# A change to a kernel

A Trainium2 kernel in Tile for eight cores. Each change is traced through the code before it is run; then its result is given, and at the end why.

## The reference

~~~python
import numpy as np
import jax
import jax.numpy as jnp
def _softmax(x, axis=-1):
    return jax.nn.softmax(x, axis=axis)
def _gelu(x):
    return jax.nn.gelu(x, approximate=True)
def _silu(x):
    return jax.nn.silu(x)
def _sigmoid(x):
    return jax.nn.sigmoid(x)
def _layernorm(x, axis=-1, eps=1e-05):
    m = jnp.mean(x, axis=axis, keepdims=True)
    v = jnp.var(x, axis=axis, keepdims=True)
    return (x - m) / jnp.sqrt(v + eps)
def _scatter_add(tgt, idx, src, axis=0):
    return tgt.at[idx].add(src)
def _segment_sum(src, seg, n):
    return jax.ops.segment_sum(src, seg, n)
kernel_name = 'mk_seq_postln_d1_jaxref_r8_63142f'
def setup_float32(seed: int=0):
    np.random.seed(seed)
    _w = jnp.asarray
    def _L0_attn_setup():
        import jax, jax.numpy as jnp
        import numpy as np
        import math
        N_HEAD = 16
        N_EMBD = 128
        HEAD_D = N_EMBD // N_HEAD
        BASE = 1250
        def rope(Y):
            d = Y.shape[-1]
            t = Y.shape[-2]
            theta = BASE ** (-2.0 * jnp.arange(d // 2, dtype=Y.dtype) / d)
            theta2 = jnp.concatenate([theta, theta], axis=0)
            pos = jnp.arange(1, t + 1, dtype=Y.dtype)
            C = pos[:, None] * theta2[None, :]
            cos, sin = (jnp.cos(C), jnp.sin(C))
            Y2 = jnp.concatenate([-Y[..., d // 2:], Y[..., :d // 2]], axis=-1)
            return Y * cos + Y2 * sin
        key = jax.random.key(0)
        ks = jax.random.split(key, 9)
        s = 0.02
        x = jax.random.normal(ks[0], (4, 256, N_EMBD), dtype=jnp.float32)
        Wq = jax.random.normal(ks[1], (N_EMBD, N_EMBD), dtype=jnp.float32) * s
        bq = jnp.zeros((N_EMBD,), dtype=jnp.float32)
        Wk = jax.random.normal(ks[2], (N_EMBD, N_EMBD), dtype=jnp.float32) * s
        bk = jnp.zeros((N_EMBD,), dtype=jnp.float32)
        Wv = jax.random.normal(ks[3], (N_EMBD, N_EMBD), dtype=jnp.float32) * s
        bv = jnp.zeros((N_EMBD,), dtype=jnp.float32)
        Wo = jax.random.normal(ks[4], (N_EMBD, N_EMBD), dtype=jnp.float32) * s
        bo = jnp.zeros((N_EMBD,), dtype=jnp.float32)
        return {'x': x, 'Wq': Wq, 'bq': bq, 'Wk': Wk, 'bk': bk, 'Wv': Wv, 'bv': bv, 'Wo': Wo, 'bo': bo}
    _L0_attn_in = _L0_attn_setup()
    def _L0_ffn_setup():
        import jax, jax.numpy as jnp
        import numpy as np
        key = jax.random.key(0)
        k1, k2, k3 = jax.random.split(key, 3)
        B, S, D, E, H = (4, 256, 128, 8, 128)
        x = jax.random.normal(k1, (B, S, D), dtype=jnp.float32)
        Wg = jax.random.normal(k2, (D, E), dtype=jnp.float32) / np.sqrt(D)
        We = jax.random.normal(k3, (E, D, H), dtype=jnp.float32) / np.sqrt(D)
        be = jnp.zeros((E, H), dtype=jnp.float32)
        return {'x': x, 'Wg': Wg, 'We': We, 'be': be}
    _L0_ffn_in = _L0_ffn_setup()
    _d = {'L0_attn_x': _L0_attn_in['x'], 'L0_attn_Wq': _L0_attn_in['Wq'], 'L0_attn_bq': _L0_attn_in['bq'], 'L0_attn_Wk': _L0_attn_in['Wk'], 'L0_attn_bk': _L0_attn_in['bk'], 'L0_attn_Wv': _L0_attn_in['Wv'], 'L0_attn_bv': _L0_attn_in['bv'], 'L0_attn_Wo': _L0_attn_in['Wo'], 'L0_attn_bo': _L0_attn_in['bo'], 'L0_ffn_Wg': _L0_ffn_in['Wg'], 'L0_ffn_We': _L0_ffn_in['We'], 'L0_ffn_be': _L0_ffn_in['be']}
    _x0 = _d['L0_attn_x']
    _d['L0_attn_x'] = jax.random.normal(jax.random.fold_in(jax.random.key(0), 1), (16, 512, 128), dtype=_x0.dtype)
    del _x0
    return _d
def reference_float32(L0_attn_x, L0_attn_Wq, L0_attn_bq, L0_attn_Wk, L0_attn_bk, L0_attn_Wv, L0_attn_bv, L0_attn_Wo, L0_attn_bo, L0_ffn_Wg, L0_ffn_We, L0_ffn_be):
    def _L0_attn_ref(x, Wq, bq, Wk, bk, Wv, bv, Wo, bo):
        import jax, jax.numpy as jnp
        import numpy as np
        import math
        N_HEAD = 16
        N_EMBD = 128
        HEAD_D = N_EMBD // N_HEAD
        BASE = 1250
        def rope(Y):
            d = Y.shape[-1]
            t = Y.shape[-2]
            theta = BASE ** (-2.0 * jnp.arange(d // 2, dtype=Y.dtype) / d)
            theta2 = jnp.concatenate([theta, theta], axis=0)
            pos = jnp.arange(1, t + 1, dtype=Y.dtype)
            C = pos[:, None] * theta2[None, :]
            cos, sin = (jnp.cos(C), jnp.sin(C))
            Y2 = jnp.concatenate([-Y[..., d // 2:], Y[..., :d // 2]], axis=-1)
            return Y * cos + Y2 * sin
        b, t, _ = x.shape
        def split_heads(y):
            return y.reshape(b, t, N_HEAD, HEAD_D).transpose(0, 2, 1, 3)
        q = split_heads(x @ Wq.T + bq)
        k = split_heads(x @ Wk.T + bk)
        v = split_heads(x @ Wv.T + bv)
        q, k = (rope(q), rope(k))
        scale = math.sqrt(HEAD_D)
        att = jnp.einsum('bhqd,bhkd->bhqk', q, k) / scale
        mask = jnp.tril(jnp.ones((t, t), dtype=bool))
        att = jnp.where(mask, att, -jnp.inf)
        att = jax.nn.softmax(att, axis=-1)
        y = jnp.einsum('bhqk,bhkd->bhqd', att, v)
        y = y.transpose(0, 2, 1, 3).reshape(b, t, N_EMBD)
        return y @ Wo.T + bo
    def _L0_ffn_ref(x, Wg, We, be):
        import jax, jax.numpy as jnp
        import numpy as np
        B, S, D = x.shape
        E = Wg.shape[1]
        T = B * S
        xf = x.reshape(T, D)
        gates = jax.nn.softmax(xf @ Wg, axis=-1)
        top_g, top_i = jax.lax.top_k(gates, 2)
        top_g = top_g / jnp.sum(top_g, axis=-1, keepdims=True)
        tok = jnp.arange(T)
        dispatch = jnp.zeros((E, T), dtype=gates.dtype)
        for i in range(2):
            dispatch = dispatch.at[top_i[:, i], tok].add(top_g[:, i])
        y = jnp.einsum('td,edh->eth', xf, We) + be[:, None, :]
        out = jnp.einsum('et,eth->th', dispatch, y)
        return out.reshape(B, S, -1)
    x = L0_attn_x
    x = _layernorm(x + _L0_attn_ref(x, L0_attn_Wq, L0_attn_bq, L0_attn_Wk, L0_attn_bk, L0_attn_Wv, L0_attn_bv, L0_attn_Wo, L0_attn_bo), axis=-1)
    x = _layernorm(x + _L0_ffn_ref(x, L0_ffn_Wg, L0_ffn_We, L0_ffn_be), axis=-1)
    return x
_drawn_inputs = setup_float32
def setup_float32(seed=0):
    import zlib
    import numpy as np
    out = dict(_drawn_inputs(seed))
    spreads = {'L0_attn_bq': (0.0, 0.8),
     'L0_attn_bk': (0.0, 0.8),
     'L0_attn_bv': (0.0, 0.1),
     'L0_attn_bo': (0.0, 0.1),
     'L0_ffn_be': (0.0, 0.1)}
    factors = {'L0_attn_Wq': 8.0, 'L0_attn_Wk': 5.692}
    for name, (base, spread) in spreads.items():
        noise = np.random.default_rng([zlib.crc32(name.encode()), seed]).standard_normal(out[name].shape)
        drawn = base * np.exp(spread * noise) if base else spread * noise
        out[name] = jnp.asarray(drawn.astype(out[name].dtype))
    for name, factor in factors.items():
        out[name] = (out[name] * factor).astype(out[name].dtype)
    return out
def setup_inputs():
    return {k: jnp.asarray(v).astype(jnp.bfloat16) for k, v in setup_float32(0).items()}
def reference(**inputs):
    out = reference_float32(**{k: v.astype(jnp.float32) for k, v in inputs.items()})
    return jax.tree.map(lambda v: v.astype(jnp.bfloat16), out)
~~~

## The kernel

This version passes the check below. Parts that the changes do not touch are left out, as marked.

~~~python
import numpy as np
import ml_dtypes
from collections import deque
from contextlib import ExitStack
import concourse.bass as bass
from concourse import mybir
BF = mybir.dt.bfloat16
F32 = mybir.dt.float32
AF = mybir.ActivationFunctionType
OP = mybir.AluOpType
AX = mybir.AxisListType
ET = mybir.EngineType
bf16 = ml_dtypes.bfloat16
def input_shard_spec():
    return {"L0_attn_x": (("core_a", "core_b", "hbm"), None, None)}
def _consts():
    c = {}
    I = np.eye(128, dtype=np.float32)
    R = np.zeros((128, 128), np.float32)
    for h in range(16):
        for d in range(8):
            if d < 4:
                R[h * 8 + d + 4, h * 8 + d] = -1.0
            else:
                R[h * 8 + d - 4, h * 8 + d] = 1.0
    C = I - 1.0 / 128
    row0 = np.zeros((128, 128), np.float32)
    row0[0] = 1.0
    c["mats"] = np.concatenate([I, R], 1).astype(bf16)
    c["mats2"] = np.concatenate([C, np.zeros((128, 16)), row0], 1).astype(bf16)
    theta = 1250.0 ** (-2.0 * np.arange(4) / 8)
    pos = np.arange(1, 513)
    ang = theta[:, None].astype(np.float32) * pos[None, :].astype(np.float32)
    cos = np.tile(np.cos(ang), (32, 1))
    sin = np.tile(np.sin(ang), (32, 1))
    s = 1 / np.sqrt(8.0)
    cs = np.stack([cos * s, sin * s, cos, sin], 1).astype(bf16)
    c["cs"] = np.stack([cs[:, :, :256], cs[:, :, 256:]], 0)
    km = np.zeros((128, 16), np.float32)
    for p in range(128):
        km[p, p // 8] = 1
    c["km"] = km
    return c
def kernel(tc, ins, outs):
    nc = tc.nc
    K = _consts()
    x, out = ins["L0_attn_x"], outs[0]
    d_mats = nc.inline_tensor(K["mats"], name="c_mats")
    d_mats2 = nc.inline_tensor(K["mats2"], name="c_mats2")
    d_cs = nc.inline_tensor(K["cs"], name="c_cs")
    d_km = nc.inline_tensor(K["km"], name="c_km")
    W = {k: ins["L0_attn_" + k] for k in ("Wq", "Wk", "Wv", "Wo", "bq", "bk", "bv", "bo")}
    with ExitStack() as es:
        cp = es.enter_context(tc.sbuf_pool(name="const", bufs=1))
# ... lines 55 to 57 left out
        M_BUFS = {"m": 2, "l": 1, "s": 2}
        LO, HI = 1e-30, 1e30
        U = [(0, 0, (0, 1)), (0, 1, (0, 1)), (1, 0, (0, 1)), (1, 1, (0,)), (1, 1, (1,))]
# ... lines 61 to 64 left out
        mats = cp.tile([128, 256], BF, name="mats")
        ident, rotm = mats[:, 0:128], mats[:, 128:256]
        M = cp.tile([128, 272], BF, name="M")
        cen, row0 = M[:, 0:128], M[:, 144:272]
        xsA = cp.tile([128, 4, 2, 128], BF, name="xsA")
        xs = [xsA[:, u] for u in range(4)]
        w_sb = {k: cp.tile([128, 128], BF, name="w" + k) for k in ("Wq", "Wk", "Wv", "Wo")}
        cs = [cp.tile([128, 4, 256], BF, name=f"cs{i}") for i in range(2)]
        km = cp.tile([128, 16], F32, name="km")
        we = cp.tile([128, 8, 128], BF, name="we")
        bcol = {k: cp.tile([128, 1], BF, name="c" + k) for k in ("bq", "bk", "bv", "bo")}
        beS = cp.tile([128, 2, 128], BF, name="beS")
        def ldx(eng, u):
            eng.dma_start(out=xs[u], in_=x[u // 2, (u % 2) * 256:(u % 2) * 256 + 256].rearrange("(t p) d -> p t d", p=128))
        def ldb(eng, k):
            eng.dma_start(out=bcol[k][:], in_=W[k].rearrange("(p o) -> p o", o=1))
        nc.sync.dma_start(out=mats[:], in_=d_mats[:, :])
        nc.scalar.dma_start(out=w_sb["Wq"][:], in_=W["Wq"][:, :])
        ldx(nc.sync, 0)
        nc.scalar.dma_start(out=w_sb["Wk"][:], in_=W["Wk"][:, :])
        ldb(nc.sync, "bq")
        ldb(nc.scalar, "bk")
        nc.scalar.preload_act_table_set("natural_log_exp_and_others")
        nc.sync.dma_start(out=cs[0][:], in_=d_cs[0])
        nc.sync.dma_start(out=km[:], in_=d_km[:, :])
        nc.sync.dma_start(out=w_sb["Wv"][:], in_=W["Wv"][:, :])
        ldx(nc.sync, 1)
        nc.sync.dma_start(out=cs[1][:], in_=d_cs[1])
        ldx(nc.sync, 2)
        ldx(nc.sync, 3)
        nc.sync.dma_start(out=M[:], in_=d_mats2[:, :])
        nc.sync.dma_start(out=M[:, 128:136], in_=ins["L0_ffn_Wg"][:, :])
        nc.sync.dma_start(out=w_sb["Wo"][:], in_=W["Wo"][:, :])
        ldb(nc.sync, "bv")
        ldb(nc.sync, "bo")
        xall = cp.tile([128, 8, 1024], BF, name="xall")
        rsA = cp.tile([128, 8, 16], F32, name="rsA")
        fl = cp.tile([128, 8], F32, name="fl")
        flall = cp.tile([128, 8, 8], F32, name="flall")
        nc.gpsimd.memzero(fl[:])
        va = [cp.tile([128, 2, 16, 9], BF, name=f"va{u}") for u in range(4)]
        kM = [cp.tile([128, 16, 256], BF, name=f"kM{u}") for u in range(4)]
        epsc = cp.tile([128, 2], F32, name="epsc")
        onesm = cp.tile([128, 512], BF, name="onesm")
        nc.vector.memset(onesm[:], 1.0)
        nc.vector.memset(epsc[:, 0:1], 1e-5)
        nc.vector.memset(epsc[:, 1:2], 1e-10)
        nc.gpsimd.memset(va[0][:], 1.0)
        nc.gpsimd.memzero(kM[2][:])
        nc.gpsimd.memset(va[2][:], 1.0)
        nc.gpsimd.memset(va[1][:], 1.0)
        nc.gpsimd.memset(va[3][:], 1.0)
        nc.gpsimd.dma_start(out=we[:], in_=ins["L0_ffn_We"].rearrange("e d h -> d e h"))
        nc.gpsimd.memzero(beS[:])
        for i in range(2):
            nc.gpsimd.dma_start(out=beS[8 * i:8 * i + 8, i, :], in_=ins["L0_ffn_be"][:, :])
        dr = es.enter_context(tc.tile_pool(name="dram", bufs=1, space=bass.MemoryType.DRAM))
        kc = dr.tile([128, 256], BF, name="kc")
        kd = dr.tile([128, 4096], BF, name="kd")
        kd_diag = bass.AP(kd[:].tensor, kd[:].offset, [[8 * 4096 + 256, 16], [4096, 8], [1, 256]])
        d_disp = [dr.tile([16, 128], BF, name=f"d_disp{i}") for i in range(3)]
        dispB = [cp.tile([128, 16, 128], BF, name=f"dispB{i}") for i in range(3)]
        dpad = [cp.tile([128, 128], BF, name=f"dpad{i}") for i in range(5)]
        for t in dpad:
            nc.gpsimd.memzero(t[:])
        brow = cp.tile([128, 144], BF, name="brow")
        nc.gpsimd.memzero(brow[:])
        wqT = cp.tile([128, 256], BF, name="wqT")
        wkT = cp.tile([128, 256], BF, name="wkT")
        wvT = cp.tile([128, 128], BF, name="wvT")
        woM = cp.tile([128, 144], BF, name="woM")
        brot = cp.tile([128, 2], F32, name="brot")
        bres = cp.tile([128, 1], F32, name="bres")
        xT = [cp.tile([128, 256], BF, name=f"xT{u}") for u in range(4)]
        qT = [cp.tile([128, 256], BF, name=f"qT{u}") for u in range(4)]
        oT = [cp.tile([128, 256], BF, name=f"oT{i}") for i in range(4)]
        res = [cp.tile([128, 2, 128], BF, name=f"res{i}") for i in range(4)]
        every = [cp.tile([128, 8, 256], BF, name=f"every{i}") for i in range(4)]
        def mk(u, heads, kb):
            b, H, qts = U[u]
            qs = [q for q in qts if 2 * H + q >= kb]
            w = 128 * len(qs)
            n = 1024 // w
            return [(u, [(h, kb, i * w, w) for i, h in enumerate(heads[g:g + n])]) for g in range(0, len(heads), n)]
        lo, hi = list(range(8)), list(range(8, 16))
        S = []
        for u, hd, kbs in ((0, lo, (0, 1)), (0, hi, (0, 1)), (1, lo, (0, 1)), (2, lo, (0, 1)), (2, hi, (0, 1)),
                           (1, hi, (0, 1)), (1, lo, (2, 3)), (1, hi, (2, 3)),
                           (3, lo, (2, 0, 1)), (3, hi, (2, 0, 1)), (4, lo, (3, 0, 1, 2)), (4, hi, (3, 0, 1, 2))):
            for kb in kbs:
                S += mk(u, hd, kb)
        clk = {"PE": 1.7, "ACT": 0.0, "DVE": 3.0, "SP": 0.0, "Pool": 0.0}
        exps = [0]
        LAT = 0.22
        def free_act(t):
            return exps[0] >= len(S) and max(t, clk["ACT"]) + 1.0 < max(t, clk["DVE"]) + 0.6
        m_live = {"m": [], "l": [], "s": []}
        late = []
        have = {('q', 0), ('k', 0)}
        def mt(shape, dt=F32, nm="m", tag="m"):
            if exps[0] >= len(S) and use_s(tag):
                tag = "s"
            lv = m_live[tag]
            n = M_BUFS[tag]
            assert len(lv) < n or not lv[-n]
            lv.append(True)
            if tag == "s":
                return (tag, len(lv) - 1), ps_s.tile(shape, dt, name=nm, tag="sc")
            return (tag, len(lv) - 1), (ps_m if tag == "m" else ps_l).tile(shape, dt, name=nm, tag=tag)
        m_time = {}
        def tag_time(tag, cnt=1):
            t = 0.0
            lv = m_live[tag]
            for i in range(cnt):
                j = len(lv) + i - M_BUFS[tag]
                if j >= 0:
                    if lv[j]:
                        return None
                    t = max(t, m_time.get((tag, j), 0.0))
            return t
        def use_s(tag):
            a, b = tag_time(tag), tag_time("s")
            return a is None or (b is not None and b < a)
        def mfree(ix):
            m_live[ix[0]][ix[1]] = False
        def wprep(k, dst, n, act, tag="m"):
            ix, p = mt([128, 512], tag=tag)
            nc.tensor.matmul(p[:, :n], w_sb[k][:], mats[:, :n], start=True, stop=True)
            if act:
                nc.scalar.copy(dst[:], p[:, :n])
            else:
                nc.vector.tensor_copy(out=dst[:], in_=p[:, :n])
            mfree(ix)
        def prep_late():
# ... lines 199 to 220 left out
            mfree(ix)
            late.append(True)
        def xpose_pe(w):
            ix, p = mt([128, 2, 128], BF, "mt")
            for i in range(2):
                nc.tensor.transpose(p[:, i], xs[w][:, i], ident)
            return ix, p
        def xpose_dve(w, ixp):
            ix, p = ixp
            nc.vector.tensor_copy(out=xT[w][:], in_=p[:].rearrange("a b c -> a (b c)"))
            mfree(ix)
        def rope_mm(w, src):
            ix, p = mt([128, 2, 256])
            for r in range(2):
                nc.tensor.matmul(p[:, r], src[:, r * 128:(r + 1) * 128], xT[w][:], start=True, stop=True)
            return ix, p
        def rope_dve(w, ixp, dst, bk, bi, ci):
            ix, p = ixp
            t = wk.tile([128, 2, 256], BF, name="ropet")
            for r in range(2):
                bias = bcol[bk][:] if r == 0 else brot[:, bi:bi + 1]
                nc.vector.scalar_tensor_tensor(t[:, r], p[:, r], bias, cs[w % 2][:, ci + r], op0=OP.add, op1=OP.mult)
            nc.vector.tensor_add(dst, t[:, 0], t[:, 1])
            mfree(ix)
        kk = [cp.tile([128, 256], BF, name=f"kk{w}") for w in range(4)]
        def mask(w, h):
            nc.vector.tensor_scalar(kM[w][:, h], kk[w][:], km[:, h:h + 1], None, op0=OP.mult)
        def masks(w):
            if w == 3:
                clk["SP"] = max(clk["SP"], clk["DVE"]) + 5.5
                nc.sync.dma_start(out=kc[:], in_=kk[w][:])
                nc.sync.dma_start(out=kd_diag, in_=kc[:].rearrange("(h j) c -> h j c", j=8))
                nc.sync.dma_start(out=kM[w][:], in_=kd[:].rearrange("p (h c) -> p h c", c=256))
                return
            for h in range(16):
                if w == 2 and 4 <= h < 8:
                    mask(w, h)
                    continue
                if (w == 2 and h >= 12) or (w == 1 and h < 6):
                    pool_q.append((w, h, clk["DVE"]))
                else:
                    clk["SP"] = max(clk["SP"], clk["DVE"]) + 0.56
                    nc.sync.dma_start(out=kM[w][8 * h:8 * h + 8, h], in_=kk[w][8 * h:8 * h + 8, :])
        pool_q = []
        def pool_dmas(t_end):
            while pool_q and max(clk["Pool"], pool_q[0][2]) + 0.5 <= t_end:
                w, h, t = pool_q.pop(0)
                clk["Pool"] = max(clk["Pool"], t) + 0.5
                nc.gpsimd.dma_start(out=kM[w][8 * h:8 * h + 8, h], in_=kk[w][8 * h:8 * h + 8, :])
        def v_pe(w):
            ix, p = mt([128, 2, 128])
            for kb in range(2):
                nc.tensor.matmul(p[:, kb], xT[w][:, kb * 128:(kb + 1) * 128], wvT[:], start=True, stop=True)
            return ix, p
        def v_dve(w, ixp):
            ix, p = ixp
            nc.vector.tensor_copy(out=va[w][:, :, :, 0:8], in_=p[:].rearrange("p k (h d) -> p k h d", d=8))
            mfree(ix)
        def proj_x(w):
            yield "PE", 0.14, 1
            a = xpose_pe(w)
            yield "DVE", 0.2, 0
            xpose_dve(w, a)
        def proj_q(w):
            yield "PE", 0.27, 1
            pq = rope_mm(w, wqT)
            yield "DVE", 1.1, 0
            rope_dve(w, pq, qT[w][:], "bq", 0, 0)
            have.add(("q", w))
        def proj_k(w):
            yield "PE", 0.27, 1
            pk = rope_mm(w, wkT)
            yield "DVE", 1.1 + (0.8 if w == 2 else 0), 0
            rope_dve(w, pk, kk[w][:], "bk", 1, 2)
            masks(w)
            have.add(("k", w))
        def proj_v(w):
            yield "PE", 0.14, 1
            a = v_pe(w)
            yield "DVE", 0.33, 0
            v_dve(w, a)
        def proj(w):
            yield from proj_x(w)
            if w == 1:
                yield from proj_q(w)
            else:
                yield from proj_k(w)
                yield from proj_q(w)
                yield from proj_v(w)
        def proj_kv(w):
            yield from proj_k(w)
            yield from proj_v(w)
        def guard():
            mm = cp.tile([128, 2], F32, name="gmm")
# ... lines 315 to 326 left out
            flm = cp.tile([128, 1], BF, name="flm")
# ... lines 328 to 334 left out
        fli = cp.tile([1, 1], mybir.dt.int32, name="fli")
        def post(u, tail=False):
# ... lines 337 to 346 left out
            on = wk.tile([128, 2, 16, 8], BF, name="on")[:, :nt]
# ... lines 348 to 368 left out
        def ffn(xTu, oTu, nt, dp, rs_t, tail=False, j=None):
            B = [128, nt, 8]
            xv = xTu.rearrange("d (p i) -> d i p", i=nt)
            ov = oTu.rearrange("d (p i) -> d i p", i=nt)
            def centre():
                ix, p = mt([128, 512])
                nc.tensor.matmul(p[:, :128 * nt], cen, xv, start=True, stop=False)
                nc.tensor.matmul(p[:, :128 * nt], woM[:, 0:128], ov, start=False, stop=True)
                return ix, p
# ... lines 378 to 388 left out
            lg = sm.tile([128, 2, 8], F32, name="lg")[:, :nt]
            st = sm.tile([128, 2, 6], F32, name="st")[:, :nt]
            mv = sm.tile([128, 2, 2], F32, name="mv")[:, :nt]
# ... lines 392 to 398 left out
            top = sm.tile([128, 2, 8], F32, name="top")[:, :nt]
            for i in range(nt):
                nc.vector.max(top[:, i], lg[:, i])
            e = sm.tile([128, 2, 8], F32, name="e")[:, :nt]
# ... lines 403 to 405 left out
            lnv = sm.tile([128, 2], F32, name="lnv")[:, :nt]
            rstd = sm.tile([128, 2], F32, name="rstd")[:, :nt]
            std = sm.tile([128, 2], F32, name="std")[:, :nt]
            nc.scalar.activation(lnv, mv[:, :, 1], AF.Ln, bias=epsc[:, 0:1])
            nc.scalar.activation(rstd, lnv, AF.Exp, scale=-0.5)
            ee = sm.tile([128, 2, 8], F32, name="ee")[:, :nt]
# ... lines 412 to 420 left out
            rcT = wk.tile([128, 256], BF, name="rcT")
# ... lines 422 to 426 left out
            def we_mm():
                i, eh = blocks.pop(0)
                ix, p = mt([128, 4, 128], tag="s" if tail else "m")
                nc.tensor.matmul(p[:], rcv[:, i], we[:, eh * 4:eh * 4 + 4], start=True, stop=True)
                pend.append((ix, p, i, eh))
# ... lines 432 to 436 left out
            em = sm.tile([128, 2, 8], F32, name="em")[:, :nt]
            den = sm.tile([128, 2], F32, name="den")[:, :nt]
# ... lines 439 to 441 left out
            rden = sm.tile([128, 2], F32, name="rden")[:, :nt]
            nc.vector.reciprocal(rden, den)
            boosts.clear() if j is None else boosts.pop(3 + j, None)
            dT = sm.tile([128, 128], BF, name="dT")
# ... lines 446 to 449 left out
            else:
                disp = sm.tile([128, 2, 8], F32, name="disp")[:, :nt]
            nc.vector.tensor_tensor(disp, em, rden.unsqueeze(2).to_broadcast(B), op=OP.mult)
            nc.vector.tensor_tensor(dp[:, 0:8 * nt].rearrange("p (a b) -> p a b", b=8), disp, std.unsqueeze(2).to_broadcast(B), op=OP.mult)
            if j is not None:
# ... lines 455 to 464 left out
                prod = wk.tile([128, 2, 8, 128], BF, name="prod")
# ... lines 466 to 481 left out
            prod = wk.tile([128, 2, 8, 128], BF, name="prod")
# ... lines 483 to 523 left out
        def ffn_end(nt, ix, acc, mv, rs_t):
            yield "DVE", 0.35 + 0.28 * nt, 0
            st2 = sm.tile([128, 2, 6], F32, name="st2")[:, :nt]
            mv2 = sm.tile([128, 2, 2], F32, name="mv2")[:, :nt]
# ... lines 528 to 531 left out
            vv = sm.tile([128, 2], F32, name="vv")[:, :nt]
            nc.vector.scalar_tensor_tensor(vv, mv[:, :, 1], 1e-5, mv2[:, :, 1], op0=OP.mult, op1=OP.add)
            early = exps[0] < len(S) - 3
            if early:
                cc2 = wk.tile([128, 2, 128], F32, name="cc2")[:, :nt]
                for i in range(nt):
                    nc.vector.tensor_scalar(cc2[:, i], acc[:, i], mv2[:, i, 0:1], None, op0=OP.subtract)
                mfree(ix)
                clk["DVE"] += 0.3 * nt
            yield "ACT", 0.43, 0
            nc.scalar.activation(vv, vv, AF.Ln, bias=epsc[:, 1:2])
            rstd2 = sm.tile([128, 2], F32, name="rstd2")[:, :nt]
            nc.scalar.activation(rstd2, vv, AF.Exp, scale=-0.5)
            yield "DVE", (0.2 if early else 0.32) * nt, 0
            for i in range(nt):
                if early:
                    nc.vector.tensor_scalar(rs_t[:, i], cc2[:, i], rstd2[:, i:i + 1], None, op0=OP.mult)
                else:
                    nc.vector.tensor_scalar(rs_t[:, i], acc[:, i], mv2[:, i, 0:1], rstd2[:, i:i + 1], op0=OP.subtract, op1=OP.mult)
            if not early:
                mfree(ix)
# ... lines 553 to 555 left out
        done_g = set()
        cnt_u = {u: 16 * len(U[u][2]) for u in range(len(U))}
        def emit_scores(n):
            u, s = S[n]
            b, H, qts = U[u]
            sc = ps_s.tile([128, 1024], F32, name="sc")
            q1 = (qts[-1] + 1) * 128
            for h, kb, c0, w in s:
                nc.tensor.matmul(sc[:, c0:c0 + w], kM[b * 2 + kb // 2][:, h, (kb % 2) * 128:(kb % 2) * 128 + 128],
                                 qT[b * 2 + H][:, q1 - w:q1], start=True, stop=True)
            return sc
        def emit_exp(n, sc):
            u, s = S[n]
            b, H, qts = U[u]
            pt = pp.tile([128, 1024], BF, name="pt")
            nc.scalar.activation(pt[:], sc[:], AF.Exp)
            pts[n] = pt
            kb, w = s[0][1], s[0][3]
            q0 = qts[-1] + 1 - w // 128
            for h, _, c0, _ in s:
                for j in range(w // 128):
                    blk[(u, q0 + j, h, kb)] = (n, c0 + 128 * j)
            if 2 * H + q0 == kb:
                v = pt[:].rearrange("p (c x) -> p c x", x=w)[:, :, 0:128]
                nc.gpsimd.affine_select(out=v, in_=v, pattern=[[0, 1024 // w], [1, 128]], compare_op=OP.is_ge,
                                        fill=0.0, base=0, channel_multiplier=-1)
            out_g = []
            for h, _, _, _ in s:
                for q in qts:
                    if (u, q, h) not in done_g and all((u, q, h, k) in blk for k in range(2 * H + q + 1)):
                        done_g.add((u, q, h))
                        out_g.append((u, q, h))
            return out_g
        def emit_pv(g, pe_end):
            u, q, h = g
            b, H, qts = U[u]
            if u not in po_t:
                po_t[u] = ps_o.tile([128, len(qts), 16, 9], F32, name="po")
# ... lines 594 to 607 left out
        def add_gen(g, prio, ready, late_gate=False):
            gens.append([prio, ready, next(g), g])
        with tc.manual_schedule(engines={ET.PE, ET.Activation, ET.DVE, ET.SP}):
            ix, p = mt([128, 512], tag="l")
# ... lines 612 to 629 left out
            tq = wk.tile([128, 2, 256], BF, name="tq")
            for r in range(2):
                bias = bcol["bq"][:] if r == 0 else brot[:, 0:1]
                nc.scalar.activation(tq[:, r], pq[:, r], AF.Identity, bias=bias)
            mfree(iq)
            rope_dve(0, pk, kk[0][:], "bk", 1, 2)
            nc.vector.tensor_tensor(tq[:], tq[:], cs[0][:, 0:2], op=OP.mult)
            nc.vector.tensor_add(qT[0][:], tq[:, 0], tq[:, 1])
            for h in (0, 1, 2):
                mask(0, h)
            nc.scalar.activation(kM[0][:, 3], kk[0][:], AF.Copy, scale=km[:, 3:4])
            scs = {0: emit_scores(0)}
            for h in (4, 5, 6, 7):
                mask(0, h)
            wprep("Wv", wvT, 128, False)
            scs[1] = emit_scores(1)
            v_dve(0, v_pe(0))
            for h in range(8, 16):
                mask(0, h)
            N = len(S)
            sc_done = {0: 0.0, 1: 0.9}
            exp_end = {}
            nexp, nsc = 0, 2
            pvq = deque()
            pv_ready = {}
            po_time = 0.0
            holder = [None]
# ... lines 657 to 659 left out
            def slot_time(k):
                t = 0.0
                for tag, cnt in (k if isinstance(k, dict) else {"m": k}).items():
                    a = tag_time(tag, cnt)
                    if nexp >= N:
                        b = tag_time("s", cnt)
                        a = b if a is None else a if b is None else min(a, b)
                    if a is None:
                        return None
                    t = max(t, a)
                return t
            while nexp < N or pvq or gens or pending:
                for p_ in list(pending):
                    if p_[0] <= max(clk["ACT"], clk["DVE"]):
                        pending.remove(p_)
                        add_gen(p_[2], p_[1], p_[0])
                if not gens and not pvq and nexp >= N and pending:
                    p_ = pending.pop(0)
                    add_gen(p_[2], p_[1], p_[0])
                cand = []
# ... lines 680 to 694 left out
                last = None
                for i, (prio, ready, req, g) in sorted(enumerate(gens), key=lambda e: e[1][0] != 1):
                    eng, dur, k = req[:3]
                    if len(req) > 3 and not req[3]:
                        continue
                    if len(req) > 4:
                        ready = max(ready, req[4])
                    t = max(clk[eng], ready)
                    if k:
                        ts = slot_time(k)
                        if ts is None:
                            continue
                        t = max(t, ts + LAT)
                    if prio == 1:
                        last = (eng, t)
                    elif last and last[0] == eng and t < last[1] < t + dur - 0.1:
                        continue
                    if eng == "PE" and sc_t is not None and t + dur > sc_t + 0.25 and t < ready + 0.8:
                        continue
                    boost = 3.0 * (prio <= 1) + boosts.get(prio, 0.0) + 2.0 * (holder[0] is g and m_live["l"][-1])
                    cand.append((t, ready - boost if eng != "ACT" else -1.0, "gen", i))
                if not cand and pending:
                    p_ = pending.pop(0)
                    add_gen(p_[2], p_[1], p_[0])
                    continue
                assert cand, (nsc, nexp, [(g_[0], g_[2]) for g_ in gens], pvq, po_free, list(po_t), have)
                t, _, kind, i = min(cand, key=lambda c: (round(c[0], 2), c[1]))
                if kind == "sc":
                    scs[nsc] = emit_scores(nsc)
                    clk["PE"] = t + 0.54
                    sc_done[nsc] = clk["PE"]
                    nsc += 1
                elif kind == "exp":
                    new = emit_exp(nexp, scs.pop(nexp))
                    clk["ACT"] = t + 0.904
                    if nexp >= 6:
                        pool_dmas(clk["ACT"] + 0.3 if nexp < 13 else 99.0)
                    exp_end[nexp] = clk["ACT"]
                    u, st_ = S[nexp]
                    kb, w = st_[0][1], st_[0][3]
                    rdy = clk["ACT"]
                    if 2 * U[u][1] + U[u][2][-1] + 1 - w // 128 == kb:
                        clk["Pool"] = max(clk["Pool"], rdy + LAT) + (1.03 if w == 128 else 0.58)
                        rdy = clk["Pool"]
                    for g in new:
                        pvq.append(g)
                        pv_ready[g] = max([rdy] + [pv_ready.get(("b",) + (g[0], g[1], g[2]), 0.0)])
                    for h, _, _, _ in st_:
                        for q in U[u][2]:
                            pv_ready[("b", u, q, h)] = max(rdy, pv_ready.get(("b", u, q, h), 0.0))
                    if nexp == 2:
                        nc.gpsimd.memzero(kM[1][:])
                        nc.sync.dma_start(out=kd[:], in_=kM[1][:].rearrange("p h c -> p (h c)"))
                    nexp += 1
                    exps[0] = nexp
                elif kind == "pv":
                    g = pvq.popleft()
                    d = 0.027 * (2 * U[g[0]][1] + g[1] + 1)
                    clk["PE"] = t + d
                    emit_pv(g, clk["PE"])
                else:
                    prio, ready, req, g = gens[i]
                    eng, dur = req[:2]
                    if eng == "PE" and len(po_free) == len(U):
                        if junk[0] is None:
                            junk[0] = ps_o.tile([128, 512], F32, name="po")
                        for _ in range(int((t - clk["PE"] - 0.1) * 0.55 / 0.27)):
                            nc.tensor.matmul(junk[0][:], onesm[:, :128], onesm[:], start=True, stop=True)
                    clk[eng] = t + dur
                    n_po = len(po_free)
                    live = [(tag, j) for tag, lv in m_live.items() for j, x_ in enumerate(lv) if x_]
                    if isinstance(req[2], dict) and "l" in req[2]:
                        holder[0] = g
                    try:
                        req = next(g)
                        gens[i][1] = req[5] if len(req) > 5 else clk[eng] + (LAT if req[0] != eng or eng == "ACT" else 0.0)
                        gens[i][2] = req
                    except StopIteration:
                        gens.pop(i)
                    for j in live:
                        if not m_live[j[0]][j[1]]:
# ... lines 776 to 779 left out
        with tc.If(safe < 128):
# ... lines 781 to 784 left out
            with tc.For_i(0, 16, 1) as bi:
                xb = cp.tile([128, 4, 128], BF, name="s_x")
                nc.sync.dma_start(out=xb[:], in_=xall[:].rearrange("p r (c f) -> p (r c) f", c=2)[:, bass.ds(bi, 1), :].rearrange("p o (t d) -> p (o t) d", d=128))
                xTb = cp.tile([128, 512], BF, name="s_xT")
                qb = cp.tile([128, 512], BF, name="s_q")
                kb_ = cp.tile([128, 512], BF, name="s_k")
                vb = cp.tile([128, 4, 128], BF, name="s_v")
                ob = cp.tile([128, 4, 128], BF, name="s_o")
                oTb = cp.tile([128, 512], BF, name="s_oT")
                kh = cp.tile([128, 512], BF, name="s_kh")
                sb = cp.tile([128, 512], F32, name="s_s")
                pb = cp.tile([128, 512], BF, name="s_p")
                pT = cp.tile([128, 128], BF, name="s_pT")
                tr = cp.tile([128, 2, 256], BF, name="s_t")
                sdp = cp.tile([128, 128], BF, name="s_dp")
                mx = cp.tile([128, 1], F32, name="s_mx")
                sm_ = cp.tile([128, 1], F32, name="s_sm")
                rs_t = [cp.tile([128, 2, 128], BF, name=f"s_r{i}") for i in range(2)]
# ... lines 803 to 808 left out
                for hf in range(2):
                    cols = slice(hf * 256, hf * 256 + 256)
                    for src, dst, bk, bi_, ci in ((wqT, qb, "bq", 0, 0), (wkT, kb_, "bk", 1, 2)):
                        ix, p = mt([128, 2, 256])
                        for r in range(2):
                            nc.tensor.matmul(p[:, r], src[:, r * 128:(r + 1) * 128], xTb[:, cols], start=True, stop=True)
                            bias = bcol[bk][:] if r == 0 else brot[:, bi_:bi_ + 1]
                            nc.vector.scalar_tensor_tensor(tr[:, r], p[:, r], bias, cs[hf][:, ci + r], op0=OP.add, op1=OP.mult)
                        nc.vector.tensor_add(dst[:, cols], tr[:, 0], tr[:, 1])
                        mfree(ix)
                for t in range(4):
                    ix, p = mt([128, 128])
                    nc.tensor.matmul(p[:], xTb[:, t * 128:(t + 1) * 128], wvT[:], start=True, stop=True)
                    nc.vector.tensor_copy(out=vb[:, t], in_=p[:])
                    mfree(ix)
                for h in range(16):
                    nc.vector.tensor_scalar(kh[:], kb_[:], km[:, h:h + 1], None, op0=OP.mult)
                    for qt in range(4):
                        n = (qt + 1) * 128
                        ix, p = mt([128, 512])
                        nc.tensor.matmul(p[:, :n], qb[:, qt * 128:n], kh[:, :n], start=True, stop=True)
                        nc.vector.tensor_copy(out=sb[:, :n], in_=p[:, :n])
                        mfree(ix)
                        nc.gpsimd.affine_select(out=sb[:, qt * 128:n], in_=sb[:, qt * 128:n], pattern=[[-1, 128]], compare_op=OP.is_ge,
                                                fill=-1e30, base=0, channel_multiplier=1)
                        nc.vector.reduce_max(mx[:], sb[:, :n], axis=AX.X)
                        nc.vector.tensor_scalar(mx[:], mx[:], -1.0, None, op0=OP.mult)
                        nc.scalar.activation(pb[:, :n], sb[:, :n], AF.Exp, bias=mx[:], accum_out=sm_[:])
                        nc.vector.reciprocal(sm_[:], sm_[:])
                        po_s = ps_o.tile([128, 8], F32, name="po")
                        for t in range(qt + 1):
                            ix, p = mt([128, 128], BF, "mt")
                            nc.tensor.transpose(p[:], pb[:, t * 128:(t + 1) * 128], ident)
                            nc.vector.tensor_copy(out=pT[:], in_=p[:])
                            mfree(ix)
                            nc.tensor.matmul(po_s[:], pT[:], vb[:, t, 8 * h:8 * h + 8], start=(t == 0), stop=(t == qt))
                        nc.vector.tensor_scalar(ob[:, qt, 8 * h:8 * h + 8], po_s[:], sm_[:], None, op0=OP.mult)
                for t in range(4):
                    ix, p = mt([128, 128], BF, "mt")
# ... lines 848 to 850 left out
                for hf in range(2):
                    cols = slice(hf * 256, hf * 256 + 256)
                    for _ in ffn(xTb[:, cols], oTb[:, cols], 2, sdp, rs_t[hf]):
                        pass
                    nc.sync.dma_start(out=out[bass.ds(bi, 1), hf * 256:hf * 256 + 256, :].rearrange("o (p i) d -> p (o i) d", i=2), in_=rs_t[hf][:])
~~~

## The check

Each version is built for the chip and then run in the instruction-level simulator with its race detector on. The run must end, and the outputs must be finite and agree with the reference within bounds. A version can fail by a data race, a semaphore race, a deadlock, NaN or inf, wrong values, a read of memory that it has not written, or a refusal by the build. The simulator fills memory that was never written with NaN and refuses most reads of bytes that still belong to an earlier tile. Tile gives a tile its slot at its first write; tiles of one tag take their slots in the order in which the code first writes them, while other ready work may be reordered; a deadlock over slots is found when the kernel is built.

## Change 1, to the kernel above

~~~diff
--- before.py
+++ after.py
@@ -36,9 +36,9 @@
     s = 1 / np.sqrt(8.0)
     cs = np.stack([cos * s, sin * s, cos, sin], 1).astype(bf16)
     c["cs"] = np.stack([cs[:, :, :256], cs[:, :, 256:]], 0)
-    km = np.zeros((128, 16), np.float32)
+    km = np.zeros((128, 8), np.float32)
     for p in range(128):
-        km[p, p // 8] = 1
+        km[p, p % 64 // 8] = 1
     c["km"] = km
     return c
 def kernel(tc, ins, outs):
@@ -70,7 +70,7 @@
         xs = [xsA[:, u] for u in range(4)]
         w_sb = {k: cp.tile([128, 128], BF, name="w" + k) for k in ("Wq", "Wk", "Wv", "Wo")}
         cs = [cp.tile([128, 4, 256], BF, name=f"cs{i}") for i in range(2)]
-        km = cp.tile([128, 16], F32, name="km")
+        km = cp.tile([128, 8], F32, name="km")
         we = cp.tile([128, 8, 128], BF, name="we")
         bcol = {k: cp.tile([128, 1], BF, name="c" + k) for k in ("bq", "bk", "bv", "bo")}
         beS = cp.tile([128, 2, 128], BF, name="beS")
@@ -103,7 +103,7 @@
         flall = cp.tile([128, 8, 8], F32, name="flall")
         nc.gpsimd.memzero(fl[:])
         va = [cp.tile([128, 2, 16, 9], BF, name=f"va{u}") for u in range(4)]
-        kM = [cp.tile([128, 16, 256], BF, name=f"kM{u}") for u in range(4)]
+        kM = [cp.tile([128, 8, 256], BF, name=f"kM{u}") for u in range(4)]
         epsc = cp.tile([128, 2], F32, name="epsc")
         onesm = cp.tile([128, 512], BF, name="onesm")
         nc.vector.memset(onesm[:], 1.0)
@@ -120,8 +120,9 @@
             nc.gpsimd.dma_start(out=beS[8 * i:8 * i + 8, i, :], in_=ins["L0_ffn_be"][:, :])
         dr = es.enter_context(tc.tile_pool(name="dram", bufs=1, space=bass.MemoryType.DRAM))
         kc = dr.tile([128, 256], BF, name="kc")
-        kd = dr.tile([128, 4096], BF, name="kd")
-        kd_diag = bass.AP(kd[:].tensor, kd[:].offset, [[8 * 4096 + 256, 16], [4096, 8], [1, 256]])
+        kd = dr.tile([128, 2048], BF, name="kd")
+        nc.sync.dma_start(out=kd[:], in_=kM[2][:].rearrange("p h c -> p (h c)"))
+        kd_diag = [bass.AP(kd[:].tensor, kd[:].offset + g * 64 * 2048, [[8 * 2048 + 256, 8], [2048, 8], [1, 256]]) for g in range(2)]
         d_disp = [dr.tile([16, 128], BF, name=f"d_disp{i}") for i in range(3)]
         dispB = [cp.tile([128, 16, 128], BF, name=f"dispB{i}") for i in range(3)]
         dpad = [cp.tile([128, 128], BF, name=f"dpad{i}") for i in range(5)]
@@ -140,13 +141,14 @@
         oT = [cp.tile([128, 256], BF, name=f"oT{i}") for i in range(4)]
         res = [cp.tile([128, 2, 128], BF, name=f"res{i}") for i in range(4)]
         every = [cp.tile([128, 8, 256], BF, name=f"every{i}") for i in range(4)]
-        def mk(u, heads, kb):
+        def mk(u, slots, kb):
             b, H, qts = U[u]
             qs = [q for q in qts if 2 * H + q >= kb]
             w = 128 * len(qs)
-            n = 1024 // w
-            return [(u, [(h, kb, i * w, w) for i, h in enumerate(heads[g:g + n])]) for g in range(0, len(heads), n)]
-        lo, hi = list(range(8)), list(range(8, 16))
+            n = 512 // w
+            return [(u, [(8 * f + r, kb, 512 * f + i * w, w) for i, r in enumerate(slots[g:g + n]) for f in range(2)])
+                    for g in range(0, len(slots), n)]
+        lo, hi = list(range(4)), list(range(4, 8))
         S = []
         for u, hd, kbs in ((0, lo, (0, 1)), (0, hi, (0, 1)), (1, lo, (0, 1)), (2, lo, (0, 1)), (2, hi, (0, 1)),
                            (1, hi, (0, 1)), (1, lo, (2, 3)), (1, hi, (2, 3)),
@@ -243,30 +245,21 @@
             nc.vector.tensor_add(dst, t[:, 0], t[:, 1])
             mfree(ix)
         kk = [cp.tile([128, 256], BF, name=f"kk{w}") for w in range(4)]
-        def mask(w, h):
-            nc.vector.tensor_scalar(kM[w][:, h], kk[w][:], km[:, h:h + 1], None, op0=OP.mult)
+        def mask(w, r):
+            nc.vector.tensor_scalar(kM[w][:, r], kk[w][:], km[:, r:r + 1], None, op0=OP.mult)
         def masks(w):
-            if w == 3:
+            if w in (1, 3):
                 clk["SP"] = max(clk["SP"], clk["DVE"]) + 5.5
                 nc.sync.dma_start(out=kc[:], in_=kk[w][:])
-                nc.sync.dma_start(out=kd_diag, in_=kc[:].rearrange("(h j) c -> h j c", j=8))
+                for g in range(2):
+                    nc.sync.dma_start(out=kd_diag[g], in_=kc[64 * g:64 * g + 64, :].rearrange("(h j) c -> h j c", j=8))
                 nc.sync.dma_start(out=kM[w][:], in_=kd[:].rearrange("p (h c) -> p h c", c=256))
                 return
-            for h in range(16):
-                if w == 2 and 4 <= h < 8:
-                    mask(w, h)
-                    continue
-                if (w == 2 and h >= 12) or (w == 1 and h < 6):
-                    pool_q.append((w, h, clk["DVE"]))
-                else:
-                    clk["SP"] = max(clk["SP"], clk["DVE"]) + 0.56
-                    nc.sync.dma_start(out=kM[w][8 * h:8 * h + 8, h], in_=kk[w][8 * h:8 * h + 8, :])
-        pool_q = []
-        def pool_dmas(t_end):
-            while pool_q and max(clk["Pool"], pool_q[0][2]) + 0.5 <= t_end:
-                w, h, t = pool_q.pop(0)
-                clk["Pool"] = max(clk["Pool"], t) + 0.5
-                nc.gpsimd.dma_start(out=kM[w][8 * h:8 * h + 8, h], in_=kk[w][8 * h:8 * h + 8, :])
+            for r in range(4):
+                mask(w, r)
+            for h in (4, 12, 5, 13, 6, 14, 7, 15):
+                clk["SP"] = max(clk["SP"], clk["DVE"]) + 0.56
+                nc.sync.dma_start(out=kM[w][8 * h:8 * h + 8, h % 8], in_=kk[w][8 * h:8 * h + 8, :])
         def v_pe(w):
             ix, p = mt([128, 2, 128])
             for kb in range(2):
@@ -561,8 +554,9 @@
             sc = ps_s.tile([128, 1024], F32, name="sc")
             q1 = (qts[-1] + 1) * 128
             for h, kb, c0, w in s:
-                nc.tensor.matmul(sc[:, c0:c0 + w], kM[b * 2 + kb // 2][:, h, (kb % 2) * 128:(kb % 2) * 128 + 128],
-                                 qT[b * 2 + H][:, q1 - w:q1], start=True, stop=True)
+                half = slice(64 * (h // 8), 64 * (h // 8) + 64)
+                nc.tensor.matmul(sc[:, c0:c0 + w], kM[b * 2 + kb // 2][half, h % 8, (kb % 2) * 128:(kb % 2) * 128 + 128],
+                                 qT[b * 2 + H][half, q1 - w:q1], start=True, stop=True)
             return sc
         def emit_exp(n, sc):
             u, s = S[n]
@@ -635,19 +629,18 @@
             rope_dve(0, pk, kk[0][:], "bk", 1, 2)
             nc.vector.tensor_tensor(tq[:], tq[:], cs[0][:, 0:2], op=OP.mult)
             nc.vector.tensor_add(qT[0][:], tq[:, 0], tq[:, 1])
-            for h in (0, 1, 2):
-                mask(0, h)
-            nc.scalar.activation(kM[0][:, 3], kk[0][:], AF.Copy, scale=km[:, 3:4])
+            for r in (0, 1):
+                mask(0, r)
             scs = {0: emit_scores(0)}
-            for h in (4, 5, 6, 7):
-                mask(0, h)
+            for r in (2, 3):
+                mask(0, r)
             wprep("Wv", wvT, 128, False)
             scs[1] = emit_scores(1)
             v_dve(0, v_pe(0))
-            for h in range(8, 16):
-                mask(0, h)
+            for r in range(4, 8):
+                mask(0, r)
             N = len(S)
-            sc_done = {0: 0.0, 1: 0.9}
+            sc_done = {0: 0.0, 1: 0.6}
             exp_end = {}
             nexp, nsc = 0, 2
             pvq = deque()
@@ -721,14 +714,12 @@
                 t, _, kind, i = min(cand, key=lambda c: (round(c[0], 2), c[1]))
                 if kind == "sc":
                     scs[nsc] = emit_scores(nsc)
-                    clk["PE"] = t + 0.54
+                    clk["PE"] = t + 0.3
                     sc_done[nsc] = clk["PE"]
                     nsc += 1
                 elif kind == "exp":
                     new = emit_exp(nexp, scs.pop(nexp))
                     clk["ACT"] = t + 0.904
-                    if nexp >= 6:
-                        pool_dmas(clk["ACT"] + 0.3 if nexp < 13 else 99.0)
                     exp_end[nexp] = clk["ACT"]
                     u, st_ = S[nexp]
                     kb, w = st_[0][1], st_[0][3]
@@ -742,9 +733,6 @@
                     for h, _, _, _ in st_:
                         for q in U[u][2]:
                             pv_ready[("b", u, q, h)] = max(rdy, pv_ready.get(("b", u, q, h), 0.0))
-                    if nexp == 2:
-                        nc.gpsimd.memzero(kM[1][:])
-                        nc.sync.dma_start(out=kd[:], in_=kM[1][:].rearrange("p h c -> p (h c)"))
                     nexp += 1
                     exps[0] = nexp
                 elif kind == "pv":
@@ -822,11 +810,12 @@
                     nc.vector.tensor_copy(out=vb[:, t], in_=p[:])
                     mfree(ix)
                 for h in range(16):
-                    nc.vector.tensor_scalar(kh[:], kb_[:], km[:, h:h + 1], None, op0=OP.mult)
+                    nc.vector.tensor_scalar(kh[:], kb_[:], km[:, h % 8:h % 8 + 1], None, op0=OP.mult)
+                    half = slice(64 * (h // 8), 64 * (h // 8) + 64)
                     for qt in range(4):
                         n = (qt + 1) * 128
                         ix, p = mt([128, 512])
-                        nc.tensor.matmul(p[:, :n], qb[:, qt * 128:n], kh[:, :n], start=True, stop=True)
+                        nc.tensor.matmul(p[:, :n], qb[half, qt * 128:n], kh[half, :n], start=True, stop=True)
                         nc.vector.tensor_copy(out=sb[:, :n], in_=p[:, :n])
                         mfree(ix)
                         nc.gpsimd.affine_select(out=sb[:, qt * 128:n], in_=sb[:, qt * 128:n], pattern=[[-1, 128]], compare_op=OP.is_ge,
~~~

### Trace

1. The hunks, in order.
- `km` shrinks from [128,16] to [128,8], with ones at `p % 64 // 8`; its tile shrinks too.
- `kM` tiles go from 16 slots to 8.
- `kd` becomes [128,2048], zeroed by a DMA from `kM[2]`; `kd_diag` becomes a list of two APs.
- `mk` works on slots and puts the two heads of a slot at columns `512 * f`; `lo, hi` hold four slots each.
- `mask`/`masks` use slots; w=1 joins w=3 on the DRAM path; the Pool queue goes.
- `emit_scores` uses 64-partition operands.
- The prologue masks slots 0..7 of `kM[0]` on DVE; the ACT copy goes.
- Clock constants change; `pool_dmas` and the zeroing of `kM[1]` go.
- The fallback loop uses halves of `qb` and `kh`.

2. The mask constant. Python evaluates `p % 64 // 8` left to right. p=0 gives 0, p=63 gives 7, p=64 gives 0, p=72 gives 1, p=127 gives 7. Head 9 owns dims 72..79, which lie in half 1, slot 1; `h % 8` is 1 and `half` is 64..127. Slot 1 also holds head 1 at rows 8..15, but those rows are outside the slice. The product over the half is therefore head 9 alone. The printed DMA of `d_km` to `km` has equal shapes, and every printed column index is at most 7.

3. Schedule list. With `w = 256`, `n = 512 // w` is 2: slots [0,1] give heads 0, 8, 1, 9 at columns 0, 512, 256, 768. The next group is heads 2, 10, 3, 11. With `w = 128`, n is 4: heads 0, 8, 1, 9, 2, 10, 3, 11 at 0, 512, 128, 640, 256, 768, 384, 896. Each entry fills all 1024 columns, so `nc.scalar.activation(pt[:], sc[:], AF.Exp)` reads no unwritten column. The entry count is as before: eight heads at w=256 made two entries and still do; at w=128, one. All 16 heads come once per (u, kb), so `cnt_u` still counts correctly.

4. Does the exp side still find its blocks? `blk[(u, q0 + j, h, kb)] = (n, c0 + 128 * j)` takes c0 from the entry. For head 8, kb 0, u 0: blocks at 512 and 640, q 0 and 1. The diagonal select views pt as `(c x)` with x=w; every c0 is a multiple of w because 512 is a multiple of both 128 and 256, so the first 128 columns of each chunk are the diagonal block. It closes there. The body of `emit_pv` is partly left out; its printed inputs keep their form, with heads completed in interleaved order.

5. PSUM with row tiles. Operands starting at partition 0 and at 64 are different row tiles of the array. The Trainium skill's PSUM page says different row tiles may not write one bank at once and that software must keep them apart, and Tile gives queue order only between two TensorE instructions. So: which bank does each half write? `sc` is 1024 fp32, 4096 bytes, two banks from a bank boundary. f=0 covers columns 0..511, bank 0; f=1 covers 512..1023, bank 1. The middle pair, heads 1 and 9 at 256 and 768, is in banks 0 and 1 again; the last pair of a w=128 entry ends at 511 and 1023. No matmul crosses a bank and no bank of one entry sees both row tiles.

6. What about reuse of these banks? The next writer of an `sc` slot, another score entry or an `mt` tile of tag "sc" with full-row matmuls, must wait for the slot's release, which depends on its reader (exp or the copy), which itself waits for the earlier matmuls. The tensor engine page says matmuls complete in program order even when row tiles overlap, so a wait on the last one covers the earlier ones. The `po`, junk and m/l banks belong to other live tiles.

7. Legality. `kM[...][half, h % 8, ...]` is 64 partitions by 128 columns; `qT[...][half, q1 - w:q1]` is the same 64 partitions by w. Both start at 0 or at 64, allowed row positions, and the output starts at PSUM partition 0. Each is `start=True, stop=True`, so clearing bits of an already finished neighbour in its bank loses nothing.

8. Who writes `kM[0]`? Prologue: slots 0,1, then `emit_scores(0)`, which reads heads 0, 8, 1, 9. Slots 2,3 precede `emit_scores(1)`, which reads 2, 10, 3, 11. Slots 4..7 follow before the loop. Each mask writes all 128 partitions, so both halves are filled.

9. `kM[2]`: `nc.gpsimd.memzero(kM[2][:])` covers it whole. DVE writes slots 0..3; DMAs write h=4 to rows 32..39 slot 4, h=12 to rows 96..103 slot 4, up to h=15 at rows 120..127 slot 7. Everything else in slots 4..7 stays zero, and each head of slots 4..7 appears once in `(4, 12, 5, 13, 6, 14, 7, 15)`. The new DMA to `kd` reads `kM[2]` after the memzero and is written before any mask; tracked dependencies order both sides.

10. `kM[1]` and `kM[3]`. The memzero of `kM[1]` is gone; does any byte stay unwritten? The last DMA of the path writes all of `kM[w][:]` from all of `kd`, so none does. `kd` is fully zeroed: [128,8,256] flattens to 2048 columns. The diagonal AP addresses `64*2048*g + h*(8*2048+256) + j*2048 + c`: row 64g+8h+j, column 256h+c. First: row 0, column 0. Middle, g=1 h=1: row 72, column 256. Last: row 127, columns 1792..2047, in bounds. The source `kc[64 * g:64 * g + 64, :]` splits into 8 by 8 by 256, matching.

11. Two users now share `kc` and `kd`. Can w=3 overwrite `kc` while w=1's diagonal writes read it, or `kd` while `kM[1]` is loaded? The DMA page says a queue alone does not order DMAs. All these accesses are on Tile's DRAM tiles, including the hand-built AP on `kd[:].tensor`, so completion waits are generated. The second use overwrites exactly the same diagonal blocks, so off-diagonal zeros remain.

12. Does a wait cycle arise on SP? The `kc` load waits for `rope_dve` on DVE, already written before it. The diagonal writes wait for earlier SP DMAs and the load of `kM[w]` for those. Nothing waits on a later SP instruction. Removing Pool's deferred DMAs removes waits only; the zeroing of `kd` waits on a Pool memzero with no such dependence.

13. Does the altered clock change slots? It reorders emission, but `mt` asserts a free slot and generators proceed only when `slot_time` is not None. The candidate lines are partly left out.

14. Fallback loop: `kh` now holds two heads, and `qb[half, ...]`, `kh[half, :n]` select one. Each product has its own `mt` tile, read by DVE before its slot returns, so halves at h=7 and h=8 do not meet in a bank.

15. `guard`, `post`, `prep_late` and `ffn_end` are partly left out; no printed line of theirs uses `km` or a removed name.

16. Forecast: the riskiest access is the pair of row tiles at 0 and 64, closed by `512 * f + i * w`, which sends them to separate banks. The reuse of `kd` closes on tracked DRAM tiles. No fault was found, so a pass is expected, with residual doubt over unseen scheduling lines.

Verdict before the run: it passes the check (chance of passing: 83 in 100).

### Result

The version passed the check.

## Why change 1 passed

A near version gave wrong values:

~~~text
AssertionError: relative error 6.649199e-02 > 2e-2
assert 0.0664919937852042 < 0.02
~~~

From that version to this one (the hunks that bear on the fault; 10 others are left out):

~~~diff
--- before.py
+++ after.py
@@ -141,11 +142,12 @@
         res = [cp.tile([128, 2, 128], BF, name=f"res{i}") for i in range(4)]
         every = [cp.tile([128, 8, 256], BF, name=f"every{i}") for i in range(4)]
-        def mk(u, heads, kb):
+        def mk(u, slots, kb):
             b, H, qts = U[u]
             qs = [q for q in qts if 2 * H + q >= kb]
             w = 128 * len(qs)
-            n = 1024 // w
-            return [(u, [(h, kb, i * w, w) for i, h in enumerate(heads[g:g + n])]) for g in range(0, len(heads), n)]
-        lo, hi = list(range(8)), list(range(8, 16))
+            n = 512 // w
+            return [(u, [(8 * f + r, kb, 512 * f + i * w, w) for i, r in enumerate(slots[g:g + n]) for f in range(2)])
+                    for g in range(0, len(slots), n)]
+        lo, hi = list(range(4)), list(range(4, 8))
         S = []
         for u, hd, kbs in ((0, lo, (0, 1)), (0, hi, (0, 1)), (1, lo, (0, 1)), (2, lo, (0, 1)), (2, hi, (0, 1)),
@@ -561,11 +554,8 @@
             sc = ps_s.tile([128, 1024], F32, name="sc")
             q1 = (qts[-1] + 1) * 128
-            nh = len(s) // 2
-            for i in range(nh):
-                for h, kb, c0, w in (s[i], s[i + nh]):
-                    g = 2 * (n % 2) + c0 // 512
-                    sl = slice(32 * g, 32 * g + 32)
-                    nc.tensor.matmul(sc[:, c0:c0 + w], kM[b * 2 + kb // 2][sl, h, (kb % 2) * 128:(kb % 2) * 128 + 128],
-                                 qT[b * 2 + H][sl, q1 - w:q1], start=True, stop=True)
+            for h, kb, c0, w in s:
+                half = slice(64 * (h // 8), 64 * (h // 8) + 64)
+                nc.tensor.matmul(sc[:, c0:c0 + w], kM[b * 2 + kb // 2][half, h % 8, (kb % 2) * 128:(kb % 2) * 128 + 128],
+                                 qT[b * 2 + H][half, q1 - w:q1], start=True, stop=True)
             return sc
         def emit_exp(n, sc):
~~~

The easiest place to break was the row slice in `emit_scores`: a narrower contraction is right only if the slice holds the head's eight rows. Head h lives in rows 8h to 8h+7. `half = slice(64 * (h // 8), 64 * (h // 8) + 64)` takes the slice from the head, so heads 0 to 7 read rows 0..63 and heads 8 to 15 read rows 64..127. In `mk`, `512 * f + i * w` separately picks the column, giving each half its own bank; the Trainium skill's PSUM page forbids two row tiles in one bank at once.

The near version took the slice from the column and entry parity: `g = 2 * (n % 2) + c0 // 512`. In entry 0 heads 2 and 3 sit at columns 512 and 768, so g is 1 and rows 32..63 are read, while their data is in rows 16..31. In entry 1 heads 4 to 7 have rows 32..63 but read 64..127. Those rows are masked to zero, so the scores are zero: finite, but every unmasked key in such a block weighs the same. Entry 2 (w=128, heads 0 to 7) is right. That fits `relative error 6.649199e-02 > 2e-2`, a plain wrong value. The rule that a contraction must cover the head's rows comes from the code.

The trace in hindsight. The forecast was right. Steps 2, 3 and 5 decided it: the head's rows lie in its half, and each half writes its own bank. Step 4 stopped at `emit_pv` and step 13 at the candidate lines, both partly left out. Step 11 took it on trust that the hand-built `kd_diag` AP is tracked like the tile. The passing run, race detector on, settles these three for the simulator only; a chip run of the row tiles is not run.

To carry over. When a matmul is cut to a partition slice, check for the first entries that the slice is derived from where the head's rows lie and not from its output column or the entry number; check the bank separately.
